# A change to a kernel

A Trainium2 kernel in raw Bass. Each change is traced through the code before it is run; then its result is given, and at the end why.

## The inputs

From the reference program:

~~~python
kernel_name = 'mk_cond_resid_d2_seqx_r2_36115d'
_drawn_inputs = setup_inputs
def setup_inputs(seed: int=0):
    np.random.seed(seed)
    _w = jnp.asarray
    def _rec_inputs():
        import jax
        import jax.numpy as jnp
        _rk = jax.random.key(seed)
        x = -7.109e-05 + 0.9999 * jax.random.normal(jax.random.fold_in(_rk, 1), (32, 128, 1024), jnp.float32)
        _lenS = 128 - jax.random.randint(jax.random.fold_in(_rk, 7), (32,), 0, max(1, 128 // 4) + 1, jnp.int32)
        _lenS2 = 128 - jax.random.randint(jax.random.fold_in(_rk, 8), (32,), 0, max(1, 128 // 4) + 1, jnp.int32)
        itok_B_1_198 = jax.random.randint(jax.random.fold_in(_rk, 11), (32,), 1, 199, jnp.int32)
        cond_1 = jax.random.uniform(jax.random.fold_in(_rk, 12), (32, 1), jnp.float32, 0.0, 1.37214)
        return (x, itok_B_1_198, cond_1)
    x, itok_B_1_198, cond_1 = _rec_inputs()
    def _L0_cond_setup():
        import jax, jax.numpy as jnp
        import numpy as np
        B, C, T = (128, 128, 1024)
        S, D = (200, 128)
        key = jax.random.key(seed)
        k1, k2, k3 = jax.random.split(key, 3)
        x = jax.random.normal(k1, (B, C, T), dtype=jnp.float32)
        conditions = jax.random.randint(k2, (B,), 0, S, dtype=jnp.int64)
        weights = jax.random.normal(k3, (S, C, D), dtype=jnp.float32) / jnp.sqrt(jnp.float32(C))
        return {'x': x, 'conditions': conditions, 'weights': weights}
    _L0_cond_all = _L0_cond_setup()
    _L0_cond_in = {k: v for k, v in _L0_cond_all.items() if k in ('weights',)}
    del _L0_cond_all
    def _L1_cond_setup():
        import jax, jax.numpy as jnp
        import numpy as np
        B, S, D_MODEL, NHEAD = (4, 1024, 1024, 16)
        HEAD_DIM = D_MODEL // NHEAD
        key = jax.random.key(seed)
        ks = jax.random.split(key, 6)
        scale = 1.0 / np.sqrt(D_MODEL)
        return {'hidden_states': jax.random.normal(ks[0], (B, S, D_MODEL), dtype=jnp.float32), 'attention_precision': jax.random.uniform(ks[1], (B, 1, 1), dtype=jnp.float32, minval=0.5, maxval=2.0), 'Wq': jax.random.normal(ks[2], (D_MODEL, D_MODEL), dtype=jnp.float32) * scale, 'Wk': jax.random.normal(ks[3], (D_MODEL, D_MODEL), dtype=jnp.float32) * scale, 'Wv': jax.random.normal(ks[4], (D_MODEL, D_MODEL), dtype=jnp.float32) * scale, 'Wo': jax.random.normal(ks[5], (D_MODEL, D_MODEL), dtype=jnp.float32) * scale}
    _L1_cond_all = _L1_cond_setup()
    _L1_cond_in = {k: v for k, v in _L1_cond_all.items() if k in ('Wq', 'Wk', 'Wv', 'Wo')}
    del _L1_cond_all
    return {'x': x, 'itok_B_1_198': itok_B_1_198, 'cond_1': cond_1, 'L0_cond_weights': _L0_cond_in['weights'], 'L1_cond_Wq': _L1_cond_in['Wq'], 'L1_cond_Wk': _L1_cond_in['Wk'], 'L1_cond_Wv': _L1_cond_in['Wv'], 'L1_cond_Wo': _L1_cond_in['Wo']}
def setup_inputs(seed=0):
    import zlib
    import numpy as np
    out = dict(_drawn_inputs(seed))
    spreads = {}
    factors = {}
    for name, (base, spread) in spreads.items():
        noise = np.random.default_rng([zlib.crc32(name.encode()), seed]).standard_normal(out[name].shape)
        drawn = base * np.exp(spread * noise) if base else spread * noise
        out[name] = jnp.asarray(drawn.astype(out[name].dtype))
    for name, factor in factors.items():
        out[name] = (out[name] * factor).astype(out[name].dtype)
    return out
~~~

## The kernel

This version passes the check below. Parts that the changes do not touch are left out, as marked.

~~~python
from contextlib import ExitStack
import numpy as np
import concourse.bass as bass
from concourse import mybir
B, S, D, H, HD = 32, 128, 1024, 16, 64
GB = 4
NG = B // GB
T = GB * S
DC = D // 128
NC = 4
NW = 200
NEG = -3.0e38
NGRP = 2 * NG
STEPS = 64
PAIR = 28
NP = B // 2
T_SEV = 64
T_ATT = T_SEV + PAIR * (NP - 2)
T_END = T_ATT + NGRP * STEPS
N_OUT = GB * 2
T_PAIR = T_END + N_OUT * DC
NPAIR = (NG - 1) * GB // 2
T_OUT = T_PAIR + NPAIR * PAIR
TICK = 4
T_START = -14
GROUP = (7, 0, 1, 2, 3, 4, 5, 6, 6, 7, 0, 1, 2, 3, 4, 5)
class At:
    def __init__(self):
        self.due = {}
    def put(self, t, item):
        self.due.setdefault(round(t * TICK), []).append(item)
    def __call__(self, tick):
        return self.due.get(tick, ())
def cond_attention(nc, x, idx, cond, w0, wq, wk, wv, wo, mask_d, ident_d, out):
    f32, f32r, i32 = mybir.dt.float32, mybir.dt.float32r, mybir.dt.int32
    ACT, ALU, AX = mybir.ActivationFunctionType, mybir.AluOpType, mybir.AxisListType.X
    pe, act, dve, pool, sp = nc.tensor, nc.scalar, nc.vector, nc.gpsimd, nc.sync
    x1_d = nc.dram_tensor("x1_scratch", [B, 128, D], f32).ap()
    xth_d = nc.dram_tensor("xth_scratch", [NG, 128, DC * T], f32).ap()
    xtl_d = nc.dram_tensor("xtl_scratch", [NG, 128, DC * T], f32).ap()
    vh_d = nc.dram_tensor("vh_scratch", [2, NG, 128, GB * 512], f32).ap()
    vl_d = nc.dram_tensor("vl_scratch", [2, NG, 128, GB * 512], f32).ap()
    wh_d = nc.dram_tensor("wh_scratch", [4, 128, DC * 512], f32).ap()
    wl_d = nc.dram_tensor("wl_scratch", [4, 128, DC * 512], f32).ap()
    at_d = nc.dram_tensor("at_scratch", [NG, 128, DC * T], f32).ap()
    woh_d = nc.dram_tensor("woh_scratch", [8, 128, 4 * 512], f32).ap()
    wol_d = nc.dram_tensor("wol_scratch", [8, 128, 4 * 512], f32).ap()
    with ExitStack() as ctx:
        def sb(name, shape, dt=f32, where=ctx):
            return where.enter_context(nc.sbuf_tensor("t_" + name, shape, dt))
        def pb(name):
            return ctx.enter_context(nc.psum_tensor("p_" + name, [128, 512], f32))
        def sem(name):
            return ctx.enter_context(nc.semaphore(name))
# ... lines 55 to 60 left out
        XH = [sb("XH0", [128, DC, T], f32r)]
        XL = [sb("XL0", [128, DC, T], f32r)]
        WSH, WSL = [None] * 7, [None] * 7
        def slot(n, where):
            WSH[n] = sb(f"WSH{n}", [128, 4, 512], f32r, where)
            WSL[n] = sb(f"WSL{n}", [128, 4, 512], f32r, where)
        with ExitStack() as early:
            for n in range(3):
                slot(n, early)
            with nc.sbuf_tensor("t_W0a", [128, DC, 512], f32) as tile:
                W0 = [tile]
            slot(3, early)
        WH, WL = [], []
# ... lines 74 to 76 left out
        with ExitStack() as early:
            slot(4, early)
            with nc.sbuf_tensor("t_W0b", [128, DC, 512], f32) as tile:
# ... lines 80 to 85 left out
        with nc.sbuf_tensor("t_Y1", [128, DC, 256], f32) as tile:
            Y1 = tile
        VH = [sb("VH0", [128, GB, 512], f32r)]
        with nc.sbuf_tensor("t_R1", [128, 2, D], f32) as tile:
            R1 = tile
        VL = [sb("VL0", [128, GB, 512], f32r)]
        with ExitStack() as early:
            SH = sb("SH", [128, 4, 512], f32r, early)
            SL = sb("SL", [128, 4, 512], f32r, early)
        with ExitStack() as early:
            BH = sb("BH", [128, 4, 512], f32r, early)
            BL = sb("BL", [128, 4, 512], f32r, early)
        VH.append(sb("VH1", [128, GB, 512], f32r))
        VL.append(sb("VL1", [128, GB, 512], f32r))
        with ExitStack() as early:
            XR = sb("XR", [128, DC, 256], f32, early)
            with nc.sbuf_tensor("t_TS1", [128, 4, 512], f32) as tile:
                TS = [None, tile]
            GA = sb("GA", [128, 3, 512], f32, early)
            SUM = sb("SUM", [128, 3, 512], f32, early)
            VOH = [sb(f"VOH{n}", [128, 512], f32r, early) for n in range(2)]
            VOL = [sb(f"VOL{n}", [128, 512], f32r, early) for n in range(2)]
            with nc.sbuf_tensor("t_TS0", [128, 4, 512], f32) as tile:
                TS[0] = tile
            VR = sb("VR", [128, 2, 512], f32, early)
            PR = sb("PR", [128, 512], f32, early)
            PRH = sb("PRH", [128, 512], f32r, early)
            PRL = sb("PRL", [128, 512], f32r, early)
            XT = [sb(f"XT{n}", [128, D], f32, early) for n in range(3)]
# ... lines 115 to 119 left out
        WEH = sb("WEH", [128, 4, 512], f32r)
        WEL = sb("WEL", [128, 4, 512], f32r)
        xr = [sb(f"xr{n}", [128, D]) for n in range(2)]
        PT = sb("PT", [128, GB, 256])
        PP = sb("PP", [128, GB, 2, 128])
        with nc.sbuf_tensor("t_LATE", [128, 4, 512], f32) as tile:
            LATE = tile
        KH = sb("KH", [128, GB, 256], f32r)
        KL = sb("KL", [128, GB, 256], f32r)
        QH = sb("QH", [128, T], f32r)
        QL = sb("QL", [128, T], f32r)
        PTH = sb("PTH", [128, GB, 256], f32r)
        PTL = sb("PTL", [128, GB, 256], f32r)
        AT = sb("AT", [128, 2, 2, 128])
        with nc.sbuf_tensor("t_WR", [128, 2, 512], f32) as tile:
            WR = tile
        OH = sb("OH", [128, 512], f32r)
        OL = sb("OL", [128, 512], f32r)
        PJ = [pb(f"PJ{n}") for n in range(3)]
        SC = [pb("SC0"), pb("SC1")]
        PV = [pb("PV0"), pb("PV1")]
        LP = pb("LP")
        pe_q, pe_k, pe_v, pe_o = sem("q_block"), sem("k_block"), sem("v_block"), sem("o_block")
        pe_sc, pe_pv = sem("scores"), sem("values")
        pe_a, pe_b = sem("l0_product"), sem("l0_turned")
# ... lines 145 to 147 left out
        act_v, dve_v = sem("v_high"), sem("v_low")
        pool_wi, act_wh, pool_wl = sem("l0_w_plus"), sem("l0_w_high"), sem("l0_w_low")
        act_xh, dve_xl, pool_xl, act_x1 = sem("l0_x_high"), sem("l0_x_low_dve"), sem("l0_x_low_pool"), sem("l0_x1")
        act_X, act_XR, dve_X, dve_XR = sem("x_high"), sem("x_raw"), sem("x_low"), sem("x_raw_rest")
        dve_T, act_T, dve_TL, l_T = sem("wv_sum"), sem("wv_sum_high"), sem("wv_sum_low"), [sem(f"load_wv{n}") for n in range(2)]
# ... lines 153 to 156 left out
        l_W = [sem(f"load_wq_wk{n}") for n in range(4)]
        l_W_rest = [sem(f"load_wk_rest{n}") for n in range(2)]
        l_W1 = sem("load_first_columns")
        act_Y, dve_Y = sem("y_high"), sem("y_low")
        dve_s, dve_m, act_e, dve_r = sem("masked"), sem("row_max"), sem("exp"), sem("row_recip")
        pool_n, dve_t = sem("normed"), sem("p_turned")
        act_pt, pool_pt, act_at = sem("pt_high"), sem("pt_low"), sem("at_out")
        dve_out = sem("out_row")
        dve_ix, dve_beta, pool_z = sem("index"), sem("beta"), sem("zeroed")
        l_ix, l_ident, l_mask, l_cond = sem("load_ix"), sem("load_ident"), sem("load_mask"), sem("load_cond")
        l_x = [sem(f"load_x{n}") for n in range(4)]
        l_w0 = [sem(f"load_w0_{n}") for n in range(4)]
        l_wv = [sem(f"load_wv_chunk{n}") for n in range(16)]
        l_XH = [sem(f"load_xh{n}") for n in range(2)]
        l_XL = [sem(f"load_xl{n}") for n in range(2)]
        l_V = [sem(f"load_v{n}") for n in range(2)]
        l_y = [sem(f"load_y{n}") for n in range(2)]
        l_x1 = [sem(f"load_x1_{n}") for n in range(4)]
        s_x1 = [sem(f"store_x1_{n}") for n in range(4)]
        s_xt = [sem(f"store_xt{n}") for n in range(2)]
        s_V = [sem(f"store_v{n}") for n in range(2)]
        s_at = [sem(f"store_at{n}") for n in range(2)]
        s_out = [sem(f"store_out{n}") for n in range(4)]
        l_rows = [sem(f"load_wo_rows{n}") for n in range(4)]
        pool_T = sem("wo_sum")
        act_O, dve_O, s_O = sem("wo_high"), sem("wo_low"), sem("store_wo")
        l_O = [sem(f"load_wo{n}") for n in range(8)]
        l_yp = [sem(f"load_pair{n}") for n in range(2)]
        l_xp = [sem(f"load_pair_x1_{n}") for n in range(2)]
        s_op = [sem(f"store_pair{n}") for n in range(2)]
        pool_S, act_A, dve_A = sem("pair_sum"), sem("pair_high"), sem("pair_low")
        pe_R, act_f, dve_c, pool_x = sem("product"), sem("first_product"), sem("gathered"), sem("x1_plus")
        step_at, sc_at, pv_at = At(), At(), At()
        mask_at, exp_at, recip_at, norm_at, turn0_at, turn1_at, half_at, ptl_at, at_at = (At() for _ in range(9))
        q_ev, ql_ev, kh_ev, kl_ev, vh_ev, vl_ev, v_store = (At() for _ in range(7))
        w_high, w_low = At(), At()
        l0_load, l0_w, l0_wi, l0_wh, l0_wl, l0_xh, l0_xl, l0_a, l0_x1, l0_b, l0_X, l0_XL = (At() for _ in range(12))
        X_store, X_load, V_load, y_load, y_high, y_low = (At() for _ in range(6))
        order, bank_of, before = [], {}, {}
        def block(kind, item):
            bank_of[kind, item] = len(order) % 3
            before[kind, item] = order[-3] if len(order) >= 3 else None
            order.append((kind, item))
        for n in range(2 * GB):
            block("v", n)
            for d in range(DC):
                step_at.put(8 * n + d, ("v", n, d))
            vh_ev.put(8 * n + 8, n)
            vl_ev.put(8 * n + 8.75, n)
            v_store.put(8 * n + 9.75, n)
        for d in range(DC):
            w_high.put((-8.5, -7.75, -6, -5, -0.5, 0.5, 1.5, 2.5)[d], d)
            w_low.put((-7.5, -6.5, -5, -4, 0.5, 1.5, 2.5, 3.5)[d], d)
            w_high.put(4 + 2.75 * d, 8 + d)
            w_low.put(4.75 + 2.75 * d, 8 + d)
        def plan_l0(bb, p, lead, gap=(3, 5)):
            if bb >= GB:
                l0_load.put(p - 12, bb)
                l0_w.put(p - 9, bb)
            l0_wi.put(p - 2, bb)
            l0_wh.put(p - 1, bb)
            l0_wl.put(p - 0.5, bb)
            for h in range(2):
                q = p + lead * h
                l0_xh.put(q - 0.25 if not h else q - 1, (bb, h))
                l0_xl.put(q, (bb, h))
                l0_a.put(q + gap[0], (bb, h))
                l0_x1.put(q + gap[0] + 0.75, (bb, h))
                l0_b.put(q + gap[1], (bb, h))
                l0_X.put(q + gap[1] + 0.75, (bb, h))
                l0_XL.put(q + gap[1] + (2.75 if bb >= GB and not h else 1.75), (bb, h))
        l0_wi.put(-8, 0)
        l0_wh.put(-6.5, 0)
        l0_wl.put(-6, 0)
        for h in range(2):
            l0_xh.put(-10 + h, (0, h))
            l0_xl.put(-9.5 + h, (0, h))
            l0_a.put(-5.5 + h, (0, h))
            l0_x1.put(-4 + h, (0, h))
            l0_b.put(-3 + h, (0, h))
            l0_X.put(-2 + 0.75 * h, (0, h))
            l0_XL.put(-1.5 + h, (0, h))
        for b in range(1, GB):
            plan_l0(b, 8 * b - 9, 1)
        plan_l0(GB, 41, 4, (4, 7))
        plan_l0(GB + 1, 48, 4, (4, 7))
        for p in range(3, NP):
            t = T_SEV + PAIR * (p - 2)
            plan_l0(2 * p, t - 34, 6, (4, 7))
            plan_l0(2 * p + 1, t - 21, 6, (4, 7))
        T_load, T_add, T_high, T_low = At(), At(), At(), At()
        Z_add, S_high, S_low, r_at, g_at, P_at = (At() for _ in range(6))
        for c in range(4):
            T_load.put((10, 13, 31, 50)[c], c)
            for i in range(4):
                t = (24, 33, 43, 59)[c] + i
                T_add.put(t, (c, i))
                T_high.put(t + 1, (c, i))
                T_low.put(t + 2, (c, i))
        for p in range(2, NP):
            t = T_SEV + PAIR * (p - 2)
            X_store.put(t - 4, p)
            for i in range(4):
                Z_add.put(t + (-5, -3.5, -2, 1)[i], (p, i))
                S_high.put(t + (-1.5, 0.5, 3, 6)[i], (p, i))
                S_low.put(t + (-0.5, 1.5, 4, 7)[i], (p, i))
            for i in range(7):
                P_at.put(t + 4 * i, (p, i))
            r_at.put(t + 4.25, p)
            for i, d in enumerate((8, 16, 20, 24, 28)):
                g_at.put(t + d + 0.25, (p, i))
            for i, d in enumerate((12, 21, 25, 29)):
                n = 2 * GB + 4 * (p - 2) + i
                vh_ev.put(t + d + 0.25, n)
                vl_ev.put(t + d + 1, n)
                v_store.put(t + d + 2, n)
        for p in range(2):
            X_store.put(27 + p, p)
        def quiet(cell):
            return T_ATT + 16 * cell + 21 + 9.5
        p_load, p_split, W_load = At(), At(), At()
        for m in range(16):
            p_load.put(72 + 21 * m, m)
            p_split.put(80 + 21 * m, m)
        for m in range(16, 32):
            p_load.put(quiet(1) - 22 + 11 * (m - 16) if m < 18 else quiet(m - 16) + 2.5, m)
            p_split.put(quiet(m - 14), m)
        for n, t in enumerate((T_ATT - 23.5, T_ATT - 15.5)):
            W_load.put(t, n)
        for j in range(NGRP):
            t0 = T_ATT + STEPS * j
            for c in range(NC):
                n = 4 * j + c
                for i, kind in enumerate("qk"):
                    block(kind, n)
                    for d in range(DC):
                        step_at.put(t0 + 16 * c + 8 * i + d, (kind, n, d))
                done = t0 + 16 * c + 8
                late = 2.5 if n else 0
                q_ev.put(done + late, n)
                ql_ev.put(done + late + 1, n)
                done += 8
                kh_ev.put(done + 0.25, n)
                kl_ev.put(done + 1, n)
                a = done + 5
                for u in range(GB):
                    k = u // 2
                    sc_at.put(a + k, GB * n + u)
                    mask_at.put(a + 1 + 2 * k, GB * n + u)
                    exp_at.put(a + (2, 3, 4, 5)[u], GB * n + u)
                turn0_at.put(a + 8, n)
                turn1_at.put(a + 13, n)
                for k in range(2):
                    P = 2 * n + k
                    recip_at.put(a + 4 + 2 * k, P)
                    norm_at.put(a + 4.25 + 2 * k, P)
                    half_at.put(a + 14 + k, P)
                    ptl_at.put(a + 15 + 2 * k, P)
                    v = a + 17 + k if n == 4 * NGRP - 1 else a + 18 + 2 * k
                    for z in range(2):
                        pv_at.put(v, 2 * P + z)
                    at_at.put(v + (0.75 if n == 4 * NGRP - 1 else 5.25), P)
            if j and j != NG:
                X_load.put(T_ATT + 1 if j == 1 else t0 - STEPS + (20 if j == NG + 1 else 1), j)
            V_load.put(t0 + 9 if j == 0 else t0 - STEPS + 28, j)
        t = T_ATT + STEPS * (NG - 1)
        W_load.put(t + 57, 2)
        W_load.put(t + 64.5, 3)
        W1_load = At()
        W1_load.put(t + 3, 0)
        for b in range(GB):
            t = T_END - STEPS + 2 + 12 * b
            y_load.put(t, b)
            y_high.put(t + 9.5, b)
            y_low.put(t + 11, b)
        turns = [(b, half) for half in (1, 0) for b in range(GB)]
        x1_load = At()
        for o in range(N_OUT):
            x1_load.put(T_END - 12 + 3 * o if o < 4 else T_END + 8 * o - 20, o)
        O_PLACE = (0, 1, 2, 3, 0, 1, 3, 2)
        O_load, O_add, O_split, O_fetch = At(), At(), At(), At()
        def O_cell(m):
            return quiet(19 + 5 * m // 4)
# ... lines 340 to 351 left out
        for q in range(NPAIR):
            t = T_PAIR + PAIR * q
            early = t - PAIR
            yp_load.put(T_END + (24, 34)[q] if q < 2 else t - PAIR - 8, q)
            xp_load.put(t + 5 if q == 0 else t - PAIR + 8, q)
            for i in range(4):
                S_add.put(early + (1, 3, 7, 12)[i], (q, i))
# ... lines 359 to 371 left out
        def four(tile):
            return tile.rearrange("p (k s) -> p k s", k=4)
        def x_slot(bb):
            return 3 if bb == 3 else bb % 3
        def x_tile(bb):
            if bb == 3:
                return XR[:, 0:4, :].rearrange("p d s -> p (d s)")
            return XT[x_slot(bb)][:]
        def x_uses(bb):
            return sum(x_slot(k) == x_slot(bb) for k in range(bb + 1))
        def x_prior(bb):
            return max((k for k in range(bb) if x_slot(k) == x_slot(bb)), default=None)
        def x1_stores(z):
            return sum(x_slot(k) == z for k in range(B))
        def x_cols(bb):
            return slice(bb % GB * 128, bb % GB * 128 + 128)
        opening_banks = [LP, PV[1], SC[1], PV[0], SC[0]]
        def l0_bank(bb, h):
            return opening_banks[(2 * bb + h) % 5] if bb < GB else (LP, PV[1])[h]
        def l0_bank_before(bb, h):
            i = 2 * bb + h
            if bb < GB:
                return i - 4 if i >= 5 else 0
            return 2 * GB if bb == GB else i - 1
        def wv_tile(wi):
            half, d = divmod(wi, DC)
            k, d = divmod(d, 4)
            high, low = ((WSH[(0, 2)[k]], WSL[(0, 2)[k]]) if half == 0 else (BH, BL) if k == 0 else (WSH[6], WSL[6]))
            return high[:, d, :], low[:, d, :]
        def raw_wv(c):
            return [TS[c == 1][:, n, :] for n in range(4)]
        T_PLACE = (0, 1, 3, 2)
        T_SLOT = (4, 3, 1, 5)
        def raw_x(p, b, k):
            return XR[:, 4 * k:4 * k + 4, b * 128:(b + 1) * 128]
        def x_sum(i):
            return (four(SUM[:, 0, :]), four(SUM[:, 1, :]), raw_x(0, 1, 0), four(SUM[:, 2, :]))[i]
        S_ORDER = (1, 2, 0, 3)
        def v_operand(p, i):
            if i in (0, 2, 5):
                k, b = {0: (0, 0), 2: (1, 0), 5: (1, 1)}[i]
                return tuple(t[:, 4 * k:4 * k + 4, x_cols(2 * p + b)] for t in (XH[0], XL[0]))
            s = S_ORDER[{1: 0, 3: 1, 4: 2, 6: 3}[i]]
            return four(SH[:, s, :]), four(SL[:, s, :])
        def v_bank(p, i):
            which = (0, 1, 0, 1, 2, 1, 2)[i]
            return (SC[0], SC[1], PV[0])[which] if p % 2 else PJ[which]
        def v_piece(n):
            if n < 2 * GB:
                return n % GB, n // GB
            p, i = divmod(n - 2 * GB, 4)
            b, half = ((0, 0), (1, 1), (1, 0), (0, 1))[i]
            return 2 * (p + 2) + b, half
        def v_raw(n):
            if n < 2 * GB:
                return PJ[bank_of["v", n]][:]
            p, i = divmod(n - 2 * GB, 4)
            if i == 0:
                return v_bank(p + 2, 0)[:]
            return VR[:, i % 2, :]
        def x_at_(j):
            return j % 2 if j < NG else (j + 1) % 2
        OPERAND = (0, 4, 1, 5, 3, 2, 6)
        def batches(q):
            b0 = GB * GROUP[NG + 1 + q // 2] + 2 * (q % 2)
            return b0, b0 + 1
        def operand(q, i):
            if q % 2:
                halves = XH[1][:, i, :], XL[1][:, i, :]
            elif i < 4:
                halves = VH[1][:, i, :], VL[1][:, i, :]
            elif i < 6:
                halves = tuple(t[:, 2 * (i - 4):2 * (i - 4) + 2, :].rearrange("p u s -> p (u s)") for t in (PTH, PTL))
            else:
                halves = QH[:], QL[:]
            return tuple(four(h) for h in halves)
        def w_sum(i):
            return wo_tile((0, 6, 2, 5, 4, 7, 3)[i])
        def p_bank(q, i):
            which = (0, 1, 0, 1, 2, 1, 2)[i]
            return PJ[which] if q % 2 else (LP, SC[0], SC[1])[which]
        def y_half(q, k):
            if q % 2:
                return Y1[:, 4 * k:4 * k + 4, :].rearrange("p d (b s) -> p d b s", b=2)
            return (PP[:].rearrange("p u h k -> p (u h k)"), PT[:].rearrange("p u k -> p (u k)"))[k].rearrange("p (d b s) -> p d b s", d=4, b=2)
        def sums(i):
            return (WR[:, 0, :], WR[:, 1, :], None, AT[:].rearrange("p k u s -> p (k u s)"))[i].rearrange("p (d s) -> p d s", d=4)
        def raw_operand(q, i):
            if i < 3:
                b, k = ((0, 0), (0, 1), (1, 1))[i]
                return y_half(q, k)[:, :, b, :]
            if i == 5:
                return y_half(q, 0)[:, :, 1, :]
            return sums(i - 3)
        def x1_half(q, b, half):
            tile = R1[:, b, :] if q % 2 else xr[b][:]
            return tile[:, half * 512:(half + 1) * 512]
        def out_tile(o):
            return xr[o // 2 % 2][:, 512 * (o % 2):512 * (o % 2) + 512]
        def wo_rows(place):
            return xr[place // 2][:, 512 * (place % 2):512 * (place % 2) + 512]
        def wo_tile(k):
            tiles, half = {0: ((WH[0], WL[0]), 0), 1: ((VH[0], VL[0]), 0), 2: ((WH[0], WL[0]), 1), 3: ((WEH, WEL), 0),
                           4: ((WH[1], WL[1]), 0), 5: ((XH[0], XL[0]), 0), 6: ((WH[1], WL[1]), 1), 7: ((XH[0], XL[0]), 1)}[k]
            return tuple(t[:, 4 * half:4 * half + 4, :] for t in tiles)
        def qk_piece(m):
            if m < 16:
                return PR[:], PRH[:], PRL[:]
            return xr[m % 2][:, 0:512], OH[:], OL[:]
        def y_piece(y):
            return xr[y % 2][:].rearrange("p (d s) -> p d s", d=DC)
        def loads_of(j):
            return sum(x_at_(k) == x_at_(j) for k in range(1, j + 1) if k != NG)
# ... lines 485 to 497 left out
        def three(bank, lh, ll, rh, rl, first, last, goes_on=False):
            pe.matmul(bank, lh, rh, start=first, stop=False, skip_group_check=goes_on)
            pe.matmul(bank, lh, rl, start=False, stop=False, skip_group_check=goes_on)
            return pe.matmul(bank, ll, rh, start=False, stop=last, skip_group_check=goes_on)
# ... lines 502 to 549 left out
                mm.then_inc(pe_k, 1)
        def pe_v_product(p, i):
            k = p - 2
            bank = v_bank(p, i)
            lh, ll = v_operand(p, i)
            if i in (0, 2, 5):
                pe.wait_ge(dve_X, 4 * p + {0: 1, 2: 2, 5: 4}[i])
            else:
                pe.wait_ge(dve_S, 4 * k + {1: 1, 3: 2, 4: 3, 6: 4}[i])
            if i == 0:
                pe.wait_ge(dve_v, 7 if k == 0 else 8 if k == 1 else 8 + 4 * (k - 2) + 1)
            elif i == 1:
                if k < 2:
                    pe.wait_ge(dve_v, 8)
                else:
                    pe.wait_ge(dve_g, 5 * (k - 2) + 5)
            elif i == 2:
                pe.wait_ge(act_r, k + 1)
            elif i in (3, 5, 6):
                pe.wait_ge(dve_g, 5 * k + {3: 1, 5: 2, 6: 3}[i])
            if k == 0 and i in (1, 3, 4, 5):
                pe.wait_ge(dve_TL, 16)
            for d in range(4):
                mm = three(bank[:], lh[:, d], ll[:, d], WSH[i][:, d, :], WSL[i][:, d, :], i in (0, 1, 4) and d == 0, d == 3, i in (2, 3, 5, 6))
            mm.then_inc(pe_P, 1)
        def pe_scores(U):
            n, u = divmod(U, GB)
            cols = slice(u * 128, (u + 1) * 128)
            if u == 0:
                pe.wait_ge(dve_k, 2 * n + 2)
            if U == 0:
                pe.wait_ge(dve_v, 64)
            z = u // 2
            three(SC[z][:, 256 * (u % 2):256 * (u % 2) + 256], QH[:, cols], QL[:, cols], KH[:, u, :], KL[:, u, :], True, True).then_inc(pe_sc, 1)
        def pe_values(U):
            n, u, z = U // GB, U % GB, U % 2
            j, c = divmod(n, NC)
            k = u // 2
            cc = slice(c * 128, (c + 1) * 128)
            if z == 0:
                pe.wait_ge(pool_pt, U // 2 + 1)
                if c == 0 and u == 0:
                    pe.wait_ge(l_V[j % 2], 32 * (j // 2 + 1))
                if n:
                    pe.wait_ge(act_at, 2 * n + k - 1)
            to = PV[k][:, z * 256:z * 256 + 256]
            three(to, VH[j % 2][:, u, cc], VL[j % 2][:, u, cc], PTH[:, u, :], PTL[:, u, :], True, True).then_inc(pe_pv, 1)
        def pe_l0_a(bb, h):
            bank = l0_bank(bb, h)
            if bb < GB:
                pe.wait_ge(pool_wl, bb + 1)
                pe.wait_ge(dve_xl, 2 * bb + h + 1)
                if l0_bank_before(bb, h):
                    pe.wait_ge(dve_X, l0_bank_before(bb, h))
            else:
                pe.wait_ge(pool_xl, 2 * (bb - GB) + h + 1)
                pe.wait_ge(dve_X, l0_bank_before(bb, h))
                if bb > GB and h == 1:
                    pe.wait_ge(dve_XR, bb - GB)
            three(bank[:], wh[:], wl[:], xh[h][:], xl[h][:], True, True).then_inc(pe_a, 1)
        def pe_l0_b(bb, h):
            bank = l0_bank(bb, h)
            pe.wait_ge(act_x1, 2 * bb + h + 1)
            if bb == 0 and h == 0:
                pe.wait_ge(l_ident, 16)
            for k in range(4):
                tt = h * 4 + k
                mm = pe.transpose(bank[:, k * 128:(k + 1) * 128], x_tile(bb)[:, tt * 128:(tt + 1) * 128], ident[:])
            mm.then_inc(pe_b, 1)
        def pe_out_step(tick):
            if tick < T_END * TICK or tick >= T_PAIR * TICK or tick % TICK:
                return
            o, d = divmod(tick // TICK - T_END, DC)
            b, half = turns[o]
            if d == 0:
                pe_wait_bank("o", o)
                pe.wait_ge(dve_Y, b + 1)
            quarter = ((0, 2), (1, 3))[half][d // 4]
            if b == 0 and d % 4 == 0:
                pe.wait_ge(l_O[quarter], 32)
            cols = slice(b * 128, (b + 1) * 128)
            rh, rl = wo_tile(quarter)
            mm = three(PJ[bank_of["o", o]][:], XH[1][:, d, cols], XL[1][:, d, cols], rh[:, d % 4, :], rl[:, d % 4, :], d == 0, d == DC - 1)
            if d == DC - 1:
                mm.then_inc(pe_o, 1)
        def pe_product(q, i):
            bank = p_bank(q, i)
            lh, ll = operand(q, OPERAND[i])
            rh, rl = w_sum(i)
            pe.wait_ge(dve_A, 7 * q + OPERAND[i] + 1)
            if i in (2, 3, 5, 6):
                if i == 2:
                    pe.wait_ge(act_f, q + 1)
                else:
                    pe.wait_ge(dve_c, 6 * q + {3: 1, 5: 3, 6: 4}[i])
            elif q >= 2:
                pe.wait_ge(dve_c, 6 * (q - 2) + 6)
            elif q == 1:
                pe.wait_ge(dve_out, N_OUT)
            if q == 0 and i in (1, 3, 4, 5):
                pe.wait_ge(l_O[{1: 6, 3: 5, 4: 4, 5: 7}[i]], 32)
            for d in range(4):
                mm = three(bank[:], lh[:, d], ll[:, d], rh[:, d], rl[:, d], i in (0, 1, 4) and d == 0, d == 3, i in (2, 3, 5, 6))
            mm.then_inc(pe_R, 1)
        def pe_zeros(n):
            pe.wait_ge(pool_z, 1)
            for _ in range(n):
                pe.matmul(PJ[2][:], PRL[:, 0:128], PRL[:], start=True, stop=True)
        def pe_program():
            pe_zeros(18)
            for tick in range(T_START * TICK, (T_OUT + 4) * TICK):
# ... lines 661 to 665 left out
                for q, i in R_at(tick):
                    pe_product(q, i)
                for bb, h in l0_a(tick):
                    pe_l0_a(bb, h)
                for bb, h in l0_b(tick):
                    pe_l0_b(bb, h)
                for U in sc_at(tick):
# ... lines 673 to 675 left out
        def act_x_halves(bb, h):
            act.wait_ge(l_x[x_slot(bb)], 16 * x_uses(bb))
            if bb:
                act.wait_ge(pe_a, 2 * bb + h - 1)
            act.activation(xh[h][:], x_tile(bb)[:, h * 512:(h + 1) * 512], ACT.Copy).then_inc(act_xh, 1)
# ... lines 681 to 700 left out
        def act_sum_high(p, i):
            k, s = p - 2, S_ORDER[i]
            act.wait_ge(pool_Z, 4 * k + s + 1)
            if k == 0:
                act.wait_ge(pe_v, 8)
            else:
                act.wait_ge(pe_P, 7 * (k - 1) + (1, 3, 4, 6)[i] + 1)
            act.activation(four(SH[:, s, :]), x_sum(s), ACT.Copy).then_inc(act_S, 1)
        def act_v_high(n):
            if n < 2 * GB:
                act.wait_ge(pe_v, n + 1)
            else:
                k, i = divmod(n - 2 * GB, 4)
                if i == 0:
                    act.wait_ge(pe_P, 7 * k + 3)
                else:
                    act.wait_ge(dve_g, 5 * k + (3, 4, 5)[i - 1])
            if n >= 2:
                act.wait_ge(s_V[n % 2], 32 * (n // 2))
            act.activation(VOH[n % 2][:], v_raw(n), ACT.Copy).then_inc(act_v, 1)
        def act_program():
            for tick in range(T_START * TICK, (T_OUT + 4) * TICK):
                for bb in l0_wh(tick):
                    act.wait_ge(pool_wi, bb + 1)
                    if bb:
                        act.wait_ge(pe_a, 2 * bb)
                    act.activation(wh[:], wr[bb % 4][:], ACT.Copy).then_inc(act_wh, 1)
                for bb, h in l0_xh(tick):
                    act_x_halves(bb, h)
                for bb, h in l0_x1(tick):
                    act.wait_ge(pe_a, 2 * bb + h + 1)
                    act.activation(x_tile(bb)[:, h * 512:(h + 1) * 512], l0_bank(bb, h)[:], ACT.Copy).then_inc(act_x1, 1)
                for p in r_at(tick):
# ... lines 734 to 739 left out
                    act.activation(GA[:, 0, :], v_bank(p, 0)[:], ACT.Copy).then_inc(act_r, 1)
                for bb, h in l0_X(tick):
                    act_X_half(bb, h)
                for p, i in S_high(tick):
                    act_sum_high(p, i)
                for n in vh_ev(tick):
# ... lines 746 to 749 left out
                for c, i in T_high(tick):
                    act.wait_ge(dve_T, 4 * c + i + 1)
                    act.wait_ge(dve_w, 16)
                    act.activation(WSH[T_SLOT[i]][:, c, :], raw_wv(c)[T_PLACE[i]], ACT.Copy).then_inc(act_T, 1)
                for m in p_split(tick):
                    raw, high, low = qk_piece(m)
                    act.wait_ge(l_p[m % 2], 16 * (m // 2 + 1))
# ... lines 757 to 885 left out
        def dve_program():
# ... lines 887 to 892 left out
            for tick in range(T_START * TICK, (T_OUT + 4) * TICK):
                if tick == 8 * TICK:
                    dve.wait_ge(l_cond, 16)
                    dve.tensor_scalar(beta[:], beta[:], 4.0, HD ** -0.5, ALU.min, ALU.mult).then_inc(dve_beta, 1)
                for bb, h in l0_xl(tick):
                    if bb >= GB:
                        continue
                    dve.wait_ge(act_xh, 2 * bb + h + 1)
                    dve.tensor_tensor(xl[h][:], x_tile(bb)[:, h * 512:(h + 1) * 512], xh[h][:].bitcast(f32), ALU.subtract).then_inc(dve_xl, 1)
                for p, i in g_at(tick):
                    dve_gather(p, i)
                for bb, h in l0_XL(tick):
                    dve_X_half(bb, h)
                for p, i in S_low(tick):
                    s = S_ORDER[i]
                    dve.wait_ge(act_S, 4 * (p - 2) + i + 1)
# ... lines 909 to 924 left out
                for c, i in T_low(tick):
                    dve.wait_ge(act_T, 4 * c + i + 1)
                    high, low = WSH[T_SLOT[i]][:, c, :], WSL[T_SLOT[i]][:, c, :]
                    dve.tensor_tensor(low, raw_wv(c)[T_PLACE[i]], high.bitcast(f32), ALU.subtract).then_inc(dve_TL, 1)
                for m in p_split(tick - TICK):
                    raw, high, low = qk_piece(m)
                    dve.wait_ge(act_p, m + 1)
# ... lines 932 to 1023 left out
        def pool_program():
            pool.memset(PRL[:].bitcast(f32), 0.0).then_inc(pool_z, 1)
            for tick in range(T_START * TICK, (T_OUT + 4) * TICK):
# ... lines 1027 to 1033 left out
                if tick == (T_ATT + 10) * TICK:
                    pool.wait_ge(s_V[0], 32 * 32)
                    pool.wait_ge(s_V[1], 32 * 32)
                    pool.memset(PT[:], 0.0).then_inc(pool_z, 1)
                for bb in l0_wi(tick):
                    pool.wait_ge(l_w0[bb % 4], 16 * (bb // 4 + 1))
                    if bb == 0:
                        pool.wait_ge(l_ident, 16)
                    pool.tensor_tensor(wr[bb % 4][:], wr[bb % 4][:], ident[:], ALU.add).then_inc(pool_wi, 1)
                for bb in l0_wl(tick):
                    pool.wait_ge(act_wh, bb + 1)
                    pool.tensor_tensor(wl[:], wr[bb % 4][:], wh[:].bitcast(f32), ALU.subtract).then_inc(pool_wl, 1)
                for bb, h in l0_xl(tick):
                    if bb < GB:
                        continue
                    pool.wait_ge(act_xh, 2 * bb + h + 1)
                    pool.tensor_tensor(xl[h][:], x_tile(bb)[:, h * 512:(h + 1) * 512], xh[h][:].bitcast(f32), ALU.subtract).then_inc(pool_xl, 1)
                for p, i in Z_add(tick):
                    pool_x_sum(p, i)
                for P in norm_at(tick):
# ... lines 1054 to 1095 left out
        def sp_load_x(bb):
            old = x_prior(bb)
            if old is not None:
                sp.wait_ge(pe_b, 2 * old + 2)
                sp.wait_ge(s_x1[x_slot(bb)], 16 * (x_uses(bb) - 1))
            sp.dma_start(x_tile(bb), x[bb]).then_inc(l_x[x_slot(bb)], 16)
        def sp_load_w0(bb):
            z = bb % 4
            if bb == 0:
                sp.wait_ge(dve_ix, 3)
            if bb >= 4:
                sp.wait_ge(pool_wl, bb - 3)
            r = sp.value_load(ix2[0:1, bb:bb + 1], min_val=0, max_val=NW - 1)
            sp.dma_start(wr[z][:], w0[bass.ds(r, 1), :, :].rearrange("o c d -> (o c) d")).then_inc(l_w0[z], 16)
        def sp_load_wv(wi):
            half, d = divmod(wi, DC)
            sp.dma_start(W0[half][:, d, :], wv[d * 128:(d + 1) * 128, half * 512:(half + 1) * 512]).then_inc(l_wv[wi], 16)
        def sp_load_sums(c):
            if c >= 2:
                sp.wait_ge(dve_TL, (4, 12)[c - 2])
            for place in range(4):
                r0, c0 = 512 * (place // 2) + 128 * c, 512 * (place % 2)
                sp.dma_start(raw_wv(c)[place], wv[r0:r0 + 128, c0:c0 + 512]).then_inc(l_T[c == 1], 16)
        def sp_store_X(p):
            g, cols = p // 2, slice(256 * (p % 2), 256 * (p % 2) + 256)
            sp.wait_ge(dve_X, 4 * p + 4)
            for tile, to in ((XH[0], xth_d), (XL[0], xtl_d)):
                sp.dma_start(to[g].rearrange("p (d t) -> p d t", d=DC)[:, :, cols], tile[:, :, cols].bitcast(f32)).then_inc(s_xt[p % 2], 16)
        def sp_store_v(n):
            bb, half = v_piece(n)
            g, b = divmod(bb, GB)
            cols = slice(b * 512, (b + 1) * 512)
            sp.wait_ge(dve_v, n + 1)
            sp.dma_start(vh_d[half][g][:, cols], VOH[n % 2][:].bitcast(f32)).then_inc(s_V[n % 2], 16)
            sp.dma_start(vl_d[half][g][:, cols], VOL[n % 2][:].bitcast(f32)).then_inc(s_V[n % 2], 16)
        def sp_load_qk(m):
# ... lines 1132 to 1137 left out
            elif m == 16:
                sp.wait_ge(dve_S, 4 * (NP - 2))
                sp.wait_ge(s_V[0], 32 * 32)
                sp.wait_ge(s_V[1], 32 * 32)
# ... lines 1142 to 1144 left out
        def sp_store_qk(m):
            cols = slice(m % 8 * 512, m % 8 * 512 + 512)
            raw, high, low = qk_piece(m)
            sp.wait_ge(act_p, m + 1)
            sp.dma_start(wh_d[m // 8][:, cols], high.bitcast(f32)).then_inc(s_p, 16)
            sp.wait_ge(dve_p, m + 1)
            sp.dma_start(wl_d[m // 8][:, cols], low.bitcast(f32)).then_inc(s_p, 16)
        def qk_half(n, low, cols):
            return (wh_d, wl_d)[low][n].rearrange("p (d e) -> p d e", d=DC)[:, :, cols]
        def sp_load_W(n):
            tiles = WH[n % 2], WL[n % 2]
            for part in range(1 if n % 2 == 0 else 2):
                cols = slice(0, 512) if n % 2 == 0 else slice(256 * part, 256 * part + 256)
                for low in range(2):
                    if n < 2 and part == 0:
                        if n == 0 and low == 0:
                            sp.wait_ge(s_p, 32 * 16)
                        sp.wait_ge(pe_P, 7 * (NP - 3) + 2 * n + low + 1)
                    elif n == 2 and low == 0:
                        sp.wait_ge(pe_q, 4 * NG)
# ... lines 1165 to 1167 left out
        def sp_load_W1():
            sp.wait_ge(s_p, 32 * 32)
            sp.wait_ge(pe_k, 4 * (NG - 1))
            for n in range(2):
                for low in range(2):
                    to = (XH[0], XL[0])[low][:, :, 128 * n:128 * n + 128].bitcast(f32)
                    sp.dma_start(to, qk_half(2 + n, low, slice(0, 128))).then_inc(l_W1, 16)
        def sp_load_X(j):
            z, g = x_at_(j), GROUP[j]
            if j == 1:
                sp.wait_ge(pe_P, 7 * (NP - 2))
                for n in range(2):
                    sp.wait_ge(s_xt[n], 32 * NG)
            elif j == NG + 1:
                sp.wait_ge(pe_k, 4 * NG + 1)
            else:
                sp.wait_ge(pe_k, 4 * (j - 1))
            sp.dma_start(XH[z][:].bitcast(f32).rearrange("p d t -> p (d t)"), xth_d[g]).then_inc(l_XH[z], 16)
            sp.dma_start(XL[z][:].bitcast(f32).rearrange("p d t -> p (d t)"), xtl_d[g]).then_inc(l_XL[z], 16)
        def sp_load_V(j):
            ph, g = j // NG, GROUP[j]
            if j == 0:
                sp.wait_ge(pe_P, 7 * (NP - 2))
                sp.wait_ge(s_V[0], 32 * 32)
                sp.wait_ge(s_V[1], 32 * 32)
            elif j >= 2:
                sp.wait_ge(pe_pv, 16 * (j - 1))
            for tile, src in ((VH[j % 2], vh_d), (VL[j % 2], vl_d)):
                sp.dma_start(tile[:].bitcast(f32).rearrange("p u e -> p (u e)"), src[ph][g]).then_inc(l_V[j % 2], 16)
        def sp_load_x1(o):
            b, half = turns[o]
            if o < 4:
                sp.wait_ge(dve_Y, GB)
                for z in range(3):
                    sp.wait_ge(s_x1[z], 16 * x1_stores(z))
            else:
                sp.wait_ge(s_out[o % 4], 16)
            sp.dma_start(out_tile(o), x1_d[GROUP[NG] * GB + b][:, half * 512:(half + 1) * 512]).then_inc(l_x1[o % 4], 16)
        def sp_load_y(y):
            if y == 0:
                sp.wait_ge(dve_O, 32)
                sp.wait_ge(s_at[0], 16 * NC * (NG + 1))
                sp.wait_ge(s_at[1], 16 * NC * (NG + 1))
            elif y >= 2:
                sp.wait_ge(dve_Y, y - 1)
            src = at_d[GROUP[NG]].rearrange("p (d t) -> p d t", d=DC)[:, :, y * 128:(y + 1) * 128]
            sp.dma_start(xr[y % 2][:].rearrange("p (d s) -> p d s", d=DC), src).then_inc(l_y[y % 2], 16)
        def sp_load_wo_rows(c, place):
            if c == 0 and place == 0:
                sp.wait_ge(dve_p, 32)
            elif c:
                sp.wait_ge(dve_O, 8 * (c - 1) + (5, 6, 8, 7)[place])
                if place in (0, 3):
                    sp.wait_ge(pool_T, 4 * (c - 1) + (3 if place == 0 else 4))
            r0, c0 = 512 * (place // 2) + 128 * c, 512 * (place % 2)
            sp.dma_start(wo_rows(place), wo[r0:r0 + 128, c0:c0 + 512]).then_inc(l_rows[place], 16)
        def sp_store_wo(c, k):
            m, cols = 8 * c + k, slice(c * 512, (c + 1) * 512)
            sp.wait_ge(act_O, m + 1)
            sp.dma_start(woh_d[k][:, cols], OH[:].bitcast(f32)).then_inc(s_O, 16)
            sp.wait_ge(dve_O, m + 1)
            sp.dma_start(wol_d[k][:, cols], OL[:].bitcast(f32)).then_inc(s_O, 16)
        def sp_load_wo(k, low):
            if k == 3 and not low:
                sp.wait_ge(s_O, 32 * 32)
            if k == 1:
                sp.wait_ge(pe_pv, 16 * (NGRP - 1))
            elif k in (0, 2):
                sp.wait_ge(pe_q, 64)
            elif k != 3:
                sp.wait_ge(pe_k, 64)
            sp.dma_start(wo_tile(k)[low].bitcast(f32).rearrange("p d e -> p (d e)"), (woh_d, wol_d)[low][k]).then_inc(l_O[k], 16)
# ... lines 1240 to 1254 left out
        def sp_load_pair_x1(q):
            if q == 0:
                for n in range(4):
                    sp.wait_ge(s_out[n], 16 * 2)
            elif q == 1:
                sp.wait_ge(pe_o, GB)
            else:
                sp.wait_ge(s_op[q % 2], 64 * (q // 2))
            for k, bb in enumerate(batches(q)):
                tile = R1[:, k, :] if q % 2 else xr[k][:]
                sp.dma_start(tile, x1_d[bb]).then_inc(l_xp[q % 2], 16)
        def sp_program():
# ... lines 1267 to 1284 left out
            for tick in range(T_START * TICK, (T_OUT + 4) * TICK):
                if tick == 0:
                    sp.dma_start(mask[:], mask_d).then_inc(l_mask, 16)
                    sp.dma_start(beta[:], cond.to_broadcast([128, B])).then_inc(l_cond, 16)
                for bb in l0_load(tick):
                    sp_load_x(bb)
                for bb in l0_w(tick):
                    sp_load_w0(bb)
                for c in T_load(tick):
                    sp_load_sums(c)
                for bb, h in l0_x1(tick):
                    if h == 1:
                        sp.wait_ge(act_x1, 2 * bb + 2)
# ... lines 1298 to 1300 left out
                for p in X_store(tick):
                    sp_store_X(p)
                for m in p_load(tick):
                    sp_load_qk(m)
                for m in p_split(tick - TICK):
                    sp_store_qk(m)
                for n in W_load(tick):
# ... lines 1308 to 1354 left out
_OUT = ((B, S, D), "float32")
def kernel(x, itok_B_1_198, cond_1, L0_cond_weights, L1_cond_Wq, L1_cond_Wk, L1_cond_Wv, L1_cond_Wo):
# ... lines 1357 to 1373 left out
    args = [nc.dram_tensor(n, a.shape, mybir.dt.from_np(a.dtype), kind="ExternalInput").ap() for n, a in arrays.items()]
    out = nc.dram_tensor("out", _OUT[0], mybir.dt.from_np(np.dtype(_OUT[1])), kind="ExternalOutput").ap()
# ... lines 1376 to 1379 left out
~~~

## The check

Each version is built for the chip and then run in the instruction-level simulator with its race detector on. The run must end, and the outputs must be finite and agree with the reference within bounds. A version can fail by a data race, a semaphore race, a deadlock, NaN or inf, wrong values, a read of memory that it has not written, or a refusal by the build. The simulator fills memory that was never written with NaN and refuses most reads of bytes that still belong to an earlier tile. The race detector takes semaphore waits and drains, with what follows from them, as order. Queue order serves between TensorE's matmuls and transposes, except in the row-tile case below; on another engine it does not order a compute instruction's write after an earlier compute instruction's read, whatever the distance. It also counts as data races, when nothing orders them, two engines on one PSUM bank and 32-partition quadrant, reads included; two matmuls from different row tiles of one tiling mode into one bank and quadrant; and two Pool instructions in which different Q7 cores both read or both write the same 16 partitions, the cores being counted from each operand's start partition. A wait on an engine's compute instruction covers its earlier compute instructions. Most reads of SBUF or PSUM bytes last written under another tensor's name are refused, padding included.

## Change 1, to the kernel above

~~~diff
--- before.py
+++ after.py
@@ -209,22 +209,34 @@
             w_low.put((-7.5, -6.5, -5, -4, 0.5, 1.5, 2.5, 3.5)[d], d)
             w_high.put(4 + 2.75 * d, 8 + d)
             w_low.put(4.75 + 2.75 * d, 8 + d)
-        def plan_l0(bb, p, lead, gap=(3, 5)):
-            if bb >= GB:
-                l0_load.put(p - 12, bb)
-                l0_w.put(p - 9, bb)
+        def plan_l0(bb, p):
             l0_wi.put(p - 2, bb)
             l0_wh.put(p - 1, bb)
             l0_wl.put(p - 0.5, bb)
             for h in range(2):
-                q = p + lead * h
+                q = p + h
                 l0_xh.put(q - 0.25 if not h else q - 1, (bb, h))
                 l0_xl.put(q, (bb, h))
-                l0_a.put(q + gap[0], (bb, h))
-                l0_x1.put(q + gap[0] + 0.75, (bb, h))
-                l0_b.put(q + gap[1], (bb, h))
-                l0_X.put(q + gap[1] + 0.75, (bb, h))
-                l0_XL.put(q + gap[1] + (2.75 if bb >= GB and not h else 1.75), (bb, h))
+                l0_a.put(q + 3, (bb, h))
+                l0_x1.put(q + 3.75, (bb, h))
+                l0_b.put(q + 5, (bb, h))
+                l0_X.put(q + 5.75, (bb, h))
+                l0_XL.put(q + 6.75, (bb, h))
+        def plan_l0_pair(bb, p):
+            l0_load.put(p - 18, bb)
+            l0_w.put(p - 21, bb)
+            l0_wi.put(p - 13, bb)
+            l0_wh.put(p - 9.75, bb)
+            l0_wl.put(p - 9, bb)
+            for h in range(2):
+                q = p + 3 * h
+                l0_xh.put(p + (-12, -9.5)[h], (bb, h))
+                l0_xl.put(p + (-11, -8.5)[h], (bb, h))
+                l0_a.put(q, (bb, h))
+                l0_x1.put(q + 0.75, (bb, h))
+                l0_b.put(q + 5, (bb, h))
+                l0_X.put(q + 5.75, (bb, h))
+                l0_XL.put(q + (7.5, 6.75)[h], (bb, h))
         l0_wi.put(-8, 0)
         l0_wh.put(-6.5, 0)
         l0_wl.put(-6, 0)
@@ -237,13 +249,11 @@
             l0_X.put(-2 + 0.75 * h, (0, h))
             l0_XL.put(-1.5 + h, (0, h))
         for b in range(1, GB):
-            plan_l0(b, 8 * b - 9, 1)
-        plan_l0(GB, 41, 4, (4, 7))
-        plan_l0(GB + 1, 48, 4, (4, 7))
-        for p in range(3, NP):
+            plan_l0(b, 8 * b - 9)
+        for p in range(2, NP):
             t = T_SEV + PAIR * (p - 2)
-            plan_l0(2 * p, t - 34, 6, (4, 7))
-            plan_l0(2 * p + 1, t - 21, 6, (4, 7))
+            plan_l0_pair(2 * p, t - 30)
+            plan_l0_pair(2 * p + 1, t - 16)
         T_load, T_add, T_high, T_low = At(), At(), At(), At()
         Z_add, S_high, S_low, r_at, g_at, P_at = (At() for _ in range(6))
         for c in range(4):
@@ -257,9 +267,9 @@
             t = T_SEV + PAIR * (p - 2)
             X_store.put(t - 4, p)
             for i in range(4):
-                Z_add.put(t + (-5, -3.5, -2, 1)[i], (p, i))
-                S_high.put(t + (-1.5, 0.5, 3, 6)[i], (p, i))
-                S_low.put(t + (-0.5, 1.5, 4, 7)[i], (p, i))
+                Z_add.put(t + (-4.5, -3, -1.25, 0.25)[i], (p, i))
+                S_high.put(t + (-1.25, 2.5, 5.25, 7.5)[i], (p, i))
+                S_low.put(t + (-0.25, 3.5, 6.25, 9)[i], (p, i))
             for i in range(7):
                 P_at.put(t + 4 * i, (p, i))
             r_at.put(t + 4.25, p)
@@ -276,8 +286,9 @@
             return T_ATT + 16 * cell + 21 + 9.5
         p_load, p_split, W_load = At(), At(), At()
         for m in range(16):
-            p_load.put(72 + 21 * m, m)
-            p_split.put(80 + 21 * m, m)
+            t = T_SEV + PAIR * (2 + m // 2) + (9.75, 23.25)[m % 2]
+            p_load.put(t - 9, m)
+            p_split.put(t, m)
         for m in range(16, 32):
             p_load.put(quiet(1) - 22 + 11 * (m - 16) if m < 18 else quiet(m - 16) + 2.5, m)
             p_split.put(quiet(m - 14), m)
~~~

### Trace

1. The hunks in order.
   - `plan_l0` loses `lead` and `gap` and serves only bb 1..3. The new `plan_l0_pair(bb, p)` places load, w, wi, wh, wl, xh, xl, a, x1, b, X and XL for bb >= 4. It touches `wr`, `wh`, `wl`, `xh[h]`, `xl[h]`, `x_tile`, banks LP and PV[1], and `pool_wi`, `act_wh`, `pool_wl`, `act_xh`, `pool_xl`, `pe_a`, `act_x1`, `pe_b`, `dve_X`.
   - The callers now use `t - 30` for even bb and `t - 16` for odd bb.
   - `Z_add`, `S_high` and `S_low` move: `SUM`, `SH`, `SL`, `pool_Z`, `act_S`, `dve_S`.
   - `p_load` and `p_split` for m < 16 move: `PR`, `PRH`, `PRL`. No wait or body of an instruction changes.

2. For bb 1..3, `plan_l0` writes lead 1 and gap (3, 5) into constants: a at q+3, x1 at q+3.75, b at q+5, X at q+5.75, XL at q+6.75. Those are the old times for bb < GB. This hunk is neutral for them.

3. Times for a pair with start t.
   - Even bb (base t-30): w t-51, load t-48, wi t-43, xh0 t-42, xl0 t-41, wh t-39.75, xh1 t-39.5, wl t-39, xl1 t-38.5, a0 t-30, a1 t-27, b t-25 and t-22, XL t-22.5 and t-20.25.
   - Odd bb is the same 14 later.
   - For bb=4 (t=64): load 16, wi 21, xh0 22, xl0 23, wh 24.25, wl 25, xl1 25.5, a0 34, a1 37.

4. Does `xh` get overwritten too early? ACT waits `pe_a >= 2*bb + h - 1`, the previous product on that half. For even bb from 6 on, a(bb-1,0) is at t-44 and xh0 is at t-42; a(bb-1,1) is at t-41 and xh1 is at t-39.5. `wh` waits `pe_a >= 2*bb`, reached at t-41, and is issued at t-39.75. There is neither a cycle nor a premature write here.

5. Do the loads stall? x for bb=4 goes to slot 1, whose prior user is bb=1, turned at tick 5. bb=6 goes to slot 0, prior 0. For later even bb the prior is bb-3, whose last turn is at t-64 against a load at t-48. `sp_load_w0(bb)` waits `pool_wl >= bb - 3`, an old value. Clean.

6. What orders the product after its operands? For bb >= GB, `pe_l0_a` has `pe.wait_ge(pool_xl, 2 * (bb - GB) + h + 1)` and `pe.wait_ge(dve_X, l0_bank_before(bb, h))`, then reads `wh[:], wl[:], xh[h][:], xl[h][:]`. It has no wait on `pool_wl`; that wait stands only in the bb < GB branch. `wl` must therefore be covered by Pool order ahead of the awaited `pool_xl`.
   - Old bb=4: wl at 40.5, xl0 at 41. The subtraction into `wl` preceded xl0, so waiting for xl0 covered it.
   - New bb=4: xl0 at 23, wl at 25. `pe_l0_a(4, 0)` waits `pool_xl >= 1`, which the instruction at 23 meets before `pool.tensor_tensor(wl[:], ...)` is even issued. The wait no longer covers `wl`.

7. Could another path still cover `wl(4)` by tick 34? The other wait in the call is `dve_X >= 8`, the last half of bb=3, placed at 22.75, before `wl` at 25. After `wl(4)`, Pool's next printed item is xl1 at 25.5, whose count 2 is awaited only by a1 at 37. Then comes wi of bb=5 at 35. The `pool_wl` count of 5 is first taken by the SP load of bb=8, far later. `dve_TL` comes from DVE after `act_T` after `dve_T`, with no Pool in it. No printed edge runs from `wl(4)` to a0.

8. Does a middle trip fare better? Even bb: wl at t-39, a0 at t-30.
   - `dve_X >= 2*bb - 1` is the first half of bb-1, XL at t-36.5. Its ACT side at t-38.25 follows wh at t-39.75, which may cover `wh`, but ACT takes no printed Pool wait after t-39 there.
   - Pool's later items are xl1 at t-38.5 and `Z_add` of the preceding pair at t-32.5 and t-31. Their first taker is `S_high` at t-29.25, after a0.
   - The products at t-40 and t-32 need sums of an older pair, whose last Pool add is at t-55.75; the one at t-36 needs none.

   Odd bb: wl at t-25, a0 at t-16. The `S_high` items at t-22.75 and t-20.5 wait on Pool adds no later than t-27.75. Uncovered again. Last trip, bb=31: base 440, xl0 429, wl 431, a0 440, the same shape.

9. The left-out parts of act_X_half, dve_X_half, dve_gather, pe_program and pool_program could hold further waits; they are not guessed at. The printed waits give no order for this pair of accesses.

10. The nine-step distance makes stale values unlikely in timing, so the fault is a missing order rather than wrong numbers. The Trainium skill's big-picture page says the engines run in parallel and synchronize only through semaphores, and it names unsynced access to the same memory as a hazard.

11. Sums: Z at t-4.5, -3, -1.25, +0.25; S_high at t-1.25, 2.5, 5.25, 7.5 for s = 1, 2, 0, 3. Each needs `pool_Z` up to s+1: 2 by t-3, 3 by t-1.25, 1, and 4 by t+0.25. S_low at t-0.25, 3.5, 6.25, 9 feeds products at t+4, 12, 16, 24. `act_sum_high` waits the old `pe_P` readers. These close.

12. `XR` of the next pair is first written at about t+3.75, after the last add at t+0.25, so no stall follows from the order. The q/k pieces have load t-9 and split t; m=15 is split at 339.25, well before T_ATT = 456, and the index order of m is kept. No deadlock shows.

13. Weighing: steps 4, 5, 11 and 12 close with counts. Step 6 does not: Pool's write of `wl` for bb=4 and the TensorE read in `pe_l0_a(4, 0)` have no ordering edge, and this recurs for all 27 later batches. The missing edge is there on every schedule, so the race detector should report a data race on `wl`, most likely at batch 4.

Verdict before the run: it fails with a data race (chance of passing: 5 in 100).

### Result

The version failed with a data race.

~~~text
RaceCondition: Single-core race (core 0)
READ(t_wh) without proper synchronization with prior op WRITE(t_wh) which is Activation instruction #49, but this READ is only synchronized with Activation instructions through #46.
Prior Instruction I-7172 : ACT Activation wait:S[l0_product]>=8 out=[dt.float32r@t_wh_set:[[128, 128], [1, 128]]] in=[dt.float32@t_wr0_set:[[128, 128], [1, 128]], 0, 1, 0] func=ActivationFunctionType.Copy  update:S[l0_w_high]++1
Current Instruction I-10976 :  PE Matmult wait:S[x_low]>=8 out=[dt.float32@p_LP_set:[[512, 128], [1, 512]]] in=[dt.float32r@t_xh0_set:[[512, 128], [1, 512]], dt.float32r@t_wh_set:[[128, 128], [1, 128]]] start_tensor_calc=True stop_tensor_calc=False tile_size=(128, 128) tile_position=(0, 0) 
~~~

## Trying a fix

Step 6 found the missing `pool_wl` wait. The message shows its `wh` side: Activation #49, `l0_product>=8`, writes batch 4; the PE read, `x_low>=8`, is ordered only through #46. A `pool_wl` wait orders both tiles, since Pool first awaits `act_wh`; later batches share the call.

~~~diff
--- before.py
+++ after.py
@@ -608,6 +608,6 @@
         def pe_l0_a(bb, h):
             bank = l0_bank(bb, h)
+            pe.wait_ge(pool_wl, bb + 1)
             if bb < GB:
-                pe.wait_ge(pool_wl, bb + 1)
                 pe.wait_ge(dve_xl, 2 * bb + h + 1)
                 if l0_bank_before(bb, h):
~~~

Count `bb + 1` is reached by Pool after `act_wh >= bb + 1`, so both weight tiles precede the product. For batch 4 it needs only product 8, at tick 20, so no cycle forms. The next increment of `pool_wl` follows both products through `act_wh` and `pe_a`. No space is added. The remaining risk is a second fault in the left-out evacuation or sum bodies, whose order the change also shifted. Chance of passing: 80 in 100.

The patched version passed the check.

The run confirms that with the wait in front of the branch nothing is left for the detector to report; the patched version was not run on a chip. The patch cures the fault. For h=1 the wait adds no order, since h=0 has already met the same count. The forecast has "product 8, at tick 20": batch 3 has its second product at 16 + 3 = 19. The retimed `p_load`, `Z_add` and `S_high` hunks were not tested alone.

## Why change 1 failed

Across engines only semaphore waits and drains, with what follows from them, order two accesses, and a wait on a compute instruction covers that instruction and its engine's earlier compute instructions. The check states this, and the Trainium skill's big-picture page likewise calls unsynchronized access a real hazard.

Before change 1, Pool issued `wl` at base-0.5 and `xl[0]` at base. The `pool_xl` wait therefore covered `wl` and, through `pool.wait_ge(act_wh, bb + 1)`, also `wh`. A chip could read a stale weight; the nine steps between `wl` and the product in the plan order nothing.

The trace in hindsight. Step 6 decided it: "It has no wait on `pool_wl`", with `xl[0]` now ahead of `wl` on Pool.
Step 13 is off in "should report a data race on `wl`": the reported tile is `t_wh`, read by the first matmul of `three`; batch 4 was right.
Step 8 is wrong in "base 440, xl0 429, wl 431, a0 440": for bb=31, t is 64 + 28*13 = 428, so the base is 412, with xl0 at 401, wl at 403 and a0 at 412. The order is unchanged.
Step 9's doubt about left-out lines is settled for batch 4: nothing there ordered `wh`. The patched version passed, which agrees with steps 4, 5, 11 and 12, though a pass does not test their counts one by one.

To carry over. When a change moves one producer's instructions past each other, check each consumer wait that covered an operand only because its write was issued before the awaited instruction, and follow that cover through to the operands it reached transitively.
